# A change to a kernel

A Trainium2 kernel in Tile for eight cores. Each change is traced through the code before it is run; then its result is given, and at the end why.

## The inputs

From the reference program:

~~~python
kernel_name = 'mk_adj_preln_d2_adj_r2_103d2d'
_drawn_inputs = setup_float32
def setup_float32(seed: int=0):
    np.random.seed(seed)
    _w = jnp.asarray
    def _rec_inputs():
        import jax
        import jax.numpy as jnp
        _gk = jax.random.key(0)
        x = -0.000929 + 1 * jax.random.normal(jax.random.fold_in(_gk, 1), (4096, 128), jnp.float32)
        _w = (1.0 + jnp.arange(4096, dtype=jnp.float32)) ** (-0.5)
        _w = _w / _w.mean()
        _pij = jnp.clip(0.000976562 * _w[:, None] * _w[None, :], 0.0, 1.0)
        _a = jax.random.uniform(jax.random.fold_in(_gk, 2), (4096, 4096)) < _pij
        _a = jnp.logical_or(_a, jnp.eye(4096, dtype=bool))
        _af = _a.astype(jnp.float32)
        adj = _af
        return (x, adj)
    x, adj = _rec_inputs()
    def _L0_gnn_setup():
        import jax, jax.numpy as jnp
        import numpy as np
        N = 4096
        D = 128
        EDGE_P = 0.005
        key = jax.random.key(0)
        kx, ka, kb = jax.random.split(key, 3)
        x = jax.random.normal(kx, (N, D), dtype=jnp.float32)
        adj = (jax.random.uniform(ka, (N, N)) < EDGE_P).astype(jnp.float32)
        adj = jnp.maximum(adj, jnp.eye(N, dtype=jnp.float32))
        beta = jax.random.uniform(kb, (1,), dtype=jnp.float32)
        return {'x': x, 'adj': adj, 'beta': beta}
    _L0_gnn_all = _L0_gnn_setup()
    _L0_gnn_in = {k: v for k, v in _L0_gnn_all.items() if k in ('beta',)}
    del _L0_gnn_all
    def _L1_gnn_setup():
        import jax, jax.numpy as jnp
        import numpy as np
        key = jax.random.key(0)
        k1, k2, k3, k4 = jax.random.split(key, 4)
        n, in_dim, out_dim = (8192, 128, 128)
        h = jax.random.normal(k1, (n, in_dim), dtype=jnp.float32)
        adj = jax.random.uniform(k2, (n, n), dtype=jnp.float32)
        W_self = jax.random.normal(k3, (in_dim, out_dim), dtype=jnp.float32) * (1.0 / np.sqrt(in_dim))
        W_neigh = jax.random.normal(k4, (in_dim, out_dim), dtype=jnp.float32) * (1.0 / np.sqrt(in_dim))
        return {'h': h, 'adj': adj, 'W_self': W_self, 'W_neigh': W_neigh}
    _L1_gnn_all = _L1_gnn_setup()
    _L1_gnn_in = {k: v for k, v in _L1_gnn_all.items() if k in ('W_self', 'W_neigh')}
    del _L1_gnn_all
    return {'x': x, 'adj': adj, 'L0_gnn_beta': _L0_gnn_in['beta'], 'L1_gnn_W_self': _L1_gnn_in['W_self'], 'L1_gnn_W_neigh': _L1_gnn_in['W_neigh']}
def setup_float32(seed=0):
    import zlib
    import numpy as np
    out = dict(_drawn_inputs(seed))
    spreads = {}
    factors = {}
    for name, (base, spread) in spreads.items():
        noise = np.random.default_rng([zlib.crc32(name.encode()), seed]).standard_normal(out[name].shape)
        drawn = base * np.exp(spread * noise) if base else spread * noise
        out[name] = jnp.asarray(drawn.astype(out[name].dtype))
    for name, factor in factors.items():
        out[name] = (out[name] * factor).astype(out[name].dtype)
    return out
def setup_inputs():
    return {k: jnp.asarray(v).astype(jnp.bfloat16) for k, v in setup_float32(0).items()}
~~~

## The kernel

This version passes the check below.

~~~python
from concourse import mybir
import concourse.bass as bass
from concourse.masks import make_identity
A = mybir.ActivationFunctionType
O = mybir.AluOpType
E = mybir.EngineType
BF = mybir.dt.bfloat16
F32 = mybir.dt.float32
I32 = mybir.dt.int32
BETA_SAFE = 30.0
ORDER = """
T.0.0 S.1:A S.0:B T.0.1 X.1 S.5:D S.2:C X.0 M.1:dve S.3:A X.2 S.6:B M.0:pool X.3 PV.1 M.2:dve X.5 S.11:A
M.3:pool PV.0 X.6 S.7:D T.1.1 X.11 S.8:B PV.2 X.7 T.1.0 PV.3 S.4:A X.8 ri.0 M.7:dve M.6:pool S.12:D X.4 x1.0
S.10:B M.5:dve PV.7 X.12 st.0 PV.5 ag.0 z1.0 M.4:pool T.2.0 S.9:A X.10 tp.0:D PV.6 zt.0:act T.2.1 S.13:B X.9
gp.0:D rs.0 X.13 PV.4 T.3.0 S.14:A M.8:pool g.0:act S.15:B ri.1 X.14 M.11:dve gs.0:D x1.1 PV.11 X.15 M.10:dve
bc.0 M.14.0:pool st.1 PV.8 M.9:dve PV.10 ag.1 T.3.1 rs.1 PV.9 L.1.0.0 M.12.0:pool L.1.0.1 z1.1 M.14.1:dve
L.0.0.0 tp.1:B L.0.0.1 M.12.1:dve zt.1:act PV.14 M.15.1:dve M.13.1:pool ri.2 M.15.0:dve gp.1:B PV.12 g.1:act
x1.2 M.13.0:dve PV.15 bc.1 st.2 base.0 PV.13 ag.2 z1.2 rs.2 L.2.0.0 ri.3 L.2.0.1 x1.3 tp.2:B L.3.0.0 st.3
zt.2:act L.3.0.1 ag.3 L.2.1.0 z1.3 rs.3 gp.2:D L.2.1.1 g.2:dve tp.3:B L.3.1.0 zt.3:dve L.3.1.1 bc.2 gs.2:D
gp.3:B L.1.1.0 base.2 g.3:act L.1.1.1 L.0.1.0 bc.3 L.0.1.1 gs.3:D gs.1:B base.3 L.0.2.0 base.1 L.1.2.0 L.0.2.1
L.1.2.1 L.0.3.0 L.0.3.1 L.1.3.0 rd.0 L.1.3.1 f.0 L.2.2.0 rd.1 L.2.2.1 send.0 L.2.3.0 f.1 L.2.3.1 send.1 L.3.2.0
rd.2 L.3.2.1 f.2 L.3.3.0 L.3.3.1 send.2 rd.3 f.3 send.3
""".split()
def input_shard_spec():
    rows = (("core_a", "core_b", "hbm"), None)
    return {"x": rows, "adj": rows}
def kernel(tc, ins, outs):
    nc = tc.nc
    x, adj, beta = ins["x"], ins["adj"], ins["L0_gnn_beta"]
    wself, wneigh = ins["L1_gnn_W_self"], ins["L1_gnn_W_neigh"]
    out = outs[0]
    groups = [list(range(8))]
    xv = x.rearrange("(p s) d -> p s d", s=4)
    av = adj.rearrange("(kp j s) (kq c) -> s kq j kp c", kp=4, j=32, s=4, kq=4)
    ov = out.rearrange("(r p b t) d -> b p r (t d)", r=8, p=128, b=2, t=2)
    with tc.sbuf_pool(name="const", bufs=1) as cp, \
            tc.psum_pool(name="psum", bufs=1) as pp:
        def ct(shape, dt, name):
            return cp.tile(shape, dt, name=name)
        def bank(shape, dt, place, name):
            return pp.tile(shape, dt, name=name, offset=2048 * (2 * "ABCD".index(place[0]) + int(place[1])))
        def scores(tile):
            return bank([128, 2, 512], F32, tile + "0", "scores")
        xo = ct([128, 4, 128], BF, "xo")
        ident = ct([128, 128], BF, "ident")
        ws, wn = ct([128, 128], BF, "ws"), ct([128, 128], BF, "wn")
        bt, btf = ct([128, 1], BF, "bt"), ct([128, 1], F32, "btf")
        araw = [ct([128, 4, 1024], BF, f"araw{s}") for s in range(4)]
        aT = [ct([128, 8, 2, 128, 2], BF, f"aT{s}") for s in range(4)]
        es = [ct([128, 4, 128, 2], BF, f"e{i}") for i in range(16)]
        pts = [ct([128, 4, 128, 2], BF, f"pt{i}") for i in range(16)]
        mine_h = [ct([128, 2, 130], BF, f"mine_h{b}") for b in range(2)]
        mine_t = [ct([128, 128], BF, f"mine_t{s}") for s in range(4)]
        hq = ct([128, 4, 128], BF, "hq")
        every_h = [ct([128, 8, 2, 130], BF, f"every_h{b}") for b in range(2)]
        every_t = [ct([128, 8, 128], BF, f"every_t{s}") for s in range(4)]
        mine_g = [ct([128, 130], BF, f"mine_g{s}") for s in range(4)]
        every_g = [ct([128, 8, 130], BF, f"every_g{s}") for s in range(4)]
        mine_f = [ct([128, 128], BF, f"mine_f{s}") for s in range(4)]
        every_f = [ct([128, 8, 2, 128], BF, f"every_f{b}") for b in range(2)]
        again_g = [ct([128, 8, 128], BF, f"again_g{s}") for s in range(4)]
        again_f = [ct([128, 8, 128], BF, f"again_f{s}") for s in range(4)]
        st = ct([128, 4, 6], F32, "st")
        mv = ct([128, 4, 2], F32, "mv")
        z0 = ct([128, 4, 128], BF, "z0")
        sq = ct([128, 4, 128], BF, "sq")
        s2 = ct([128, 4], F32, "s2")
        rn = ct([128, 4], F32, "rn")
        rh = ct([128, 4], F32, "rh")
        hn = ct([128, 4, 128], BF, "hn")
        junk = ct([128, 512], BF, "junk")
        tiny, neghalf = ct([128, 2], F32, "tiny"), ct([128, 1], F32, "neghalf")
        je = ct([128, 1], F32, "je")
        bsq, flag = ct([128, 1], F32, "bsq"), ct([128, 1], I32, "flag")
        nc.vector.memset(junk[:], 0.0)
        nc.vector.memset(je[:], 0.0)
        with tc.collective(replica_groups=groups, sems=16,
                           shared_outs=[t[:] for t in every_h + every_t + every_g + every_f + again_g + again_f]) as cc, \
                tc.manual_schedule(engines={E.PE, E.Activation, E.DVE, E.Pool, E.SP}):
            def bcast(dst, src, k, pat, **sizes):
                cc.remote_dma_broadcast_einops(dst[:], src[:], remote_sem=cc.sems[k], repeat=pat, sizes=sizes or None)
                cc.wait_inc(cc.sems[k], 16, acquire=[dst[:]])
                return cc.last_trigger
            def load_adj(s, kq, kp0=0, kp1=4):
                return nc.sync.dma_start(
                    out=araw[s][kq * 32:(kq + 1) * 32, kp0:kp1],
                    in_=av[s, kq, :, kp0:kp1])
            def behind(load, trigger):
                tc.add_manual_dep(load.ins, trigger.ins.name,
                                  mybir.DependencyInfo(mybir.DependencyClass.Sync, mybir.DependencyReason.DATA),
                                  reason="order of transfers")
            nc.scalar.dma_start(out=bt[:], in_=beta[:].partition_broadcast(128))
            nc.sync.dma_start(out=xo[:], in_=xv)
            for kq in range(4):
                load_adj(0, kq)
            load_adj(1, 0)
            nc.sync.dma_start(out=wn[:], in_=wneigh[:, :])
            nc.sync.dma_start(out=ws[:], in_=wself[:, :])
            nc.scalar.activation(je[:], je[:], A.Sqrt)
            make_identity(nc, ident[:])
            nc.gpsimd.memset(tiny[:, 0:1], 1e-12)
            nc.gpsimd.memset(tiny[:, 1:2], 1e-5)
            nc.gpsimd.memset(neghalf[:], -0.5)
            for b in range(2):
                nc.gpsimd.memset(mine_h[b][:, :, 128:130], 1.0)
            for s in range(4):
                nc.gpsimd.memset(mine_g[s][:, 128:130], 1.0)
            def warmup(n):
                warm = scores("A")
                for i in range(n):
                    nc.tensor.matmul(warm[:, i % 2, :], junk[:, 0:128], junk[:], start=True, stop=True)
            def stat(s):
                nc.vector.bn_stats(st[:, s, :], xo[:, s, :])
            def aggr(s):
                nc.vector.bn_aggr(mv[:, s, :], st[:, s, :])
            def zero(s):
                nc.vector.tensor_scalar(z0[:, s, :], xo[:, s, :], mv[:, s, 0:1], 0.0, op0=O.subtract, op1=O.max)
            def square(s):
                nc.scalar.activation(sq[:, s, :], z0[:, s, :], A.Square, accum_out=s2[:, s:s + 1])
            def ssum(s0, s1):
                nc.vector.scalar_tensor_tensor(rn[:, s0:s1], mv[:, s0:s1, 1], 1e-7, s2[:, s0:s1],
                                               op0=O.mult, op1=O.add)
            def root(s0, s1):
                nc.scalar.activation(rn[:, s0:s1], rn[:, s0:s1], A.Sqrt, bias=tiny[:, 0:1])
            def recip(s0, s1):
                nc.vector.reciprocal(rn[:, s0:s1], rn[:, s0:s1])
            tps = [bank([128, 128], BF, ("C0", "D0", "C1", "D1")[s], "tps") for s in range(4)]
            def norm(s):
                scaled = nc.vector.tensor_scalar(hn[:, s, :], z0[:, s, :], rn[:, s:s + 1], None, op0=O.mult)
                nc.tensor.transpose(tps[s][:], hn[:, s, :], ident[:])
                return scaled
            def give(s):
                nc.vector.tensor_copy(mine_t[s][:], tps[s][:])
                return bcast(every_t[s], mine_t[s], s, "R p f -> S p R f")
            def value(s, eng):
                return eng.tensor_scalar(mine_h[s // 2][:, s % 2, 0:128], z0[:, s, :], rh[:, s:s + 1], None, op0=O.mult)
            def query(s):
                nc.scalar.activation(hq[:, s], mine_t[s][:], A.Copy, scale=btf[:, 0:1])
            stat(0), stat(1), aggr(0), aggr(1), zero(0), zero(1)
            square(0), square(1)
            stat(2), stat(3)
            ssum(0, 1), root(0, 1)
            aggr(2), aggr(3)
            ssum(1, 2), root(1, 2)
            zero(2)
            nc.vector.tensor_copy(btf[:], bt[:])
            recip(0, 1)
            zero(3)
            square(2), square(3)
            warmup(11)
            norm(0)
            recip(1, 2), norm(1)
            ssum(2, 4), root(2, 4)
            give(0)
            give(1)
            nc.scalar.activation(rh[:], mv[:, :, 1], A.Sqrt, bias=tiny[:, 1:2])
            query(0)
            warmup(3)
            query(1)
            nc.scalar.activation(je[:], je[:], A.Exp)
            recip(2, 4), norm(2)
            nc.vector.reciprocal(rh[:], rh[:])
            last_hn = norm(3)
            value(0, nc.vector)
            give(2)
            value(1, nc.vector)
            give(3)
            warmup(4)
            query(2), query(3)
            nc.gpsimd.tensor_tensor(bsq[:], btf[:], btf[:], op=O.mult)
            nc.gpsimd.tensor_scalar(flag[:], bsq[:], BETA_SAFE * BETA_SAFE, None, op0=O.is_gt)
            bcast(every_h[0], mine_h[0], 4, "R (j a) t f -> S (R j) a t f", a=8)
            behind(load_adj(1, 1), last_hn)
            load_adj(1, 2), load_adj(1, 3)
            value(2, nc.gpsimd)
            behind(load_adj(2, 0), value(3, nc.gpsimd))
            bcast(every_h[1], mine_h[1], 5, "R (j a) t f -> S (R j) a t f", a=8)
            for kq in range(1, 4):
                load_adj(2, kq)
            for hf in range(2):
                for kq in range(4):
                    load_adj(3, kq, 2 * hf, 2 * hf + 2)
            def T(s, hf):
                nc.vector.transpose(
                    aT[s][:].rearrange("p r b q t -> p (r b) (q t)").bitcast(F32).rearrange(
                        "p m (kp j) -> p kp m j", j=32)[:, 2 * hf:2 * hf + 2],
                    araw[s][:, 2 * hf:2 * hf + 2, :].bitcast(F32).rearrange("p kp (j m) -> p kp m j", m=16))
            sps, accs, agg = {}, {}, {}
            keys_t = [every_t[s][:].rearrange("d r (j a) -> d a (r j)", a=8) for s in range(4)]
            def S(i, tile):
                s, c = divmod(i, 4)
                b, r0 = c // 2, (c % 2) * 4
                sps[i] = sp = scores(tile)[:].rearrange("p a (m t q) -> p (a m) t q", t=2, q=128)
                for rr in range(4):
                    for par in range(2):
                        nc.tensor.matmul(sp[:, rr, par, :], keys_t[2 * b + par][:, r0 + rr], hq[:, s, :],
                                         start=True, stop=True)
            def X(i):
                nc.scalar.activation(es[i][:].rearrange("p m q t -> p m t q"), sps[i], A.Exp)
            def M(i, *where):
                *hf, eng = where
                q0, q1 = (64 * hf[0], 64 * hf[0] + 64) if hf else (0, 128)
                s, c = divmod(i, 4)
                b, r0 = c // 2, (c % 2) * 4
                eng.tensor_tensor(pts[i][:, :, q0:q1], es[i][:, :, q0:q1], aT[s][:, r0:r0 + 4, b, q0:q1], op=O.mult)
            done = [0] * 4
            def PV(i):
                s, c = divmod(i, 4)
                b, r0 = c // 2, (c % 2) * 4
                if s not in accs:
                    accs[s] = bank([128, 129], F32, f"C{s % 2}", "acc")
                for rr in range(4):
                    for par in range(2):
                        nc.tensor.matmul(accs[s][:], pts[i][:, rr, :, par], every_h[b][:, r0 + rr, par, 0:129],
                                         start=(done[s] == 0), stop=(done[s] == 31))
                        done[s] += 1
            ri = [ct([128, 1], F32, f"ri{s}") for s in range(4)]
            x1 = [ct([128, 128], F32, f"x1_{s}") for s in range(4)]
            st1 = [ct([128, 6], F32, f"st1_{s}") for s in range(4)]
            mv1 = [ct([128, 2], F32, f"mv1_{s}") for s in range(4)]
            z1 = [ct([128, 128], BF, f"z1_{s}") for s in range(4)]
            z1t = [ct([128, 128], BF, f"z1t_{s}") for s in range(4)]
            rs = [ct([128, 1], F32, f"rs{s}") for s in range(4)]
            base = [ct([128, 128], F32, f"base{s}") for s in range(4)]
            rd = [ct([128, 1], F32, f"rd{s}") for s in range(4)]
            tp1, gp, gs = {}, {}, {}
            summed = [0] * 4
            def flip(s, tile):
                tp1[s] = bank([128, 128], BF, tile + "0", "tp1")
                nc.tensor.transpose(tp1[s][:], z1[s][:], ident[:])
            def project(dst, s, w, tile):
                dst[s] = bank([128, 128], F32, tile + "0", "proj")
                nc.tensor.matmul(dst[s][:], z1t[s][:], w[:], start=True, stop=True)
            def evac(s, eng):
                if eng is nc.scalar:
                    eng.copy(z1t[s][:], tp1[s][:])
                else:
                    eng.tensor_copy(z1t[s][:], tp1[s][:])
            def scale_g(s, eng):
                if eng is nc.scalar:
                    eng.activation(mine_g[s][:, 0:128], gp[s][:], A.Copy, scale=rs[s][:, 0:1])
                else:
                    eng.tensor_scalar(mine_g[s][:, 0:128], gp[s][:], rs[s][:, 0:1], None, op0=O.mult)
            def power(s):
                nc.gpsimd.tensor_scalar(rs[s][:], mv1[s][:, 1:2], 1e-5, None, op0=O.add)
                nc.gpsimd.tensor_tensor(rs[s][:], rs[s][:], neghalf[:], op=O.pow)
            def L1(s, sl, hf):
                if s not in agg:
                    agg[s] = bank([128, 129], F32, ("D1", "A0", "A1", "B1")[s], "agg")
                for r in range(4 * hf, 4 * hf + 4):
                    nc.tensor.matmul(agg[s][:], aT[s][:, r, sl // 2, :, sl % 2], every_g[sl][:, r, 0:129],
                                     start=(summed[s] == 0), stop=(summed[s] == 31))
                    summed[s] += 1
            V = nc.vector
            engines = {"dve": V, "pool": nc.gpsimd, "act": nc.scalar}
            def x_one(s):
                V.scalar_tensor_tensor(x1[s][:], accs[s][:, 0:128], ri[s][:, 0:1], xo[:, s, :], op0=O.mult, op1=O.add)
            def z_one(s):
                V.tensor_scalar(z1[s][:], x1[s][:], mv1[s][:, 0:1], 0.0, op0=O.subtract, op1=O.max)
            def own_part(s):
                V.scalar_tensor_tensor(base[s][:], gs[s][:], rs[s][:, 0:1], x1[s][:], op0=O.mult, op1=O.add)
            def degree(s):
                V.tensor_scalar(rd[s][:], agg[s][:, 128:129], 1.0, None, op0=O.max)
                V.reciprocal(rd[s][:], rd[s][:])
            def final(s):
                V.scalar_tensor_tensor(mine_f[s][:], agg[s][:, 0:128], rd[s][:, 0:1], base[s][:], op0=O.mult, op1=O.add)
            def send(s):
                dst = every_f[s // 2][:, :, s % 2, :]
                cc.remote_dma_broadcast_einops(dst, mine_f[s][:], remote_sem=cc.sems[10 + s], repeat="R p f -> S p R f")
                cc.wait_inc(cc.sems[10 + s], 16, acquire=[dst])
            steps = {
                "T": T, "S": S, "X": X, "PV": PV, "L": L1, "M": M,
                "ri": lambda s: V.reciprocal(ri[s][:], accs[s][:, 128:129]),
                "x1": x_one,
                "st": lambda s: V.bn_stats(st1[s][:], x1[s][:]),
                "ag": lambda s: V.bn_aggr(mv1[s][:], st1[s][:]),
                "z1": z_one, "rs": power, "tp": flip, "zt": evac,
                "gp": lambda s, tile: project(gp, s, wn, tile),
                "g": scale_g,
                "bc": lambda s: bcast(every_g[s], mine_g[s], 6 + s, "R (j a) f -> S (R j) a f", a=8),
                "gs": lambda s, tile: project(gs, s, ws, tile),
                "base": own_part, "rd": degree, "f": final, "send": send,
            }
            def shifted():
                rows = adj.rearrange("(p s) n -> s p n", s=4)
                anat = araw[0][:].rearrange("p a c -> p (a c)")
                sm = [araw[1 + h][:].rearrange("p a c -> p (a c)").bitcast(F32) for h in range(2)]
                pq = araw[3][:].rearrange("p a c -> p (a c)")
                turned = [pts[i][:].rearrange("p m q t -> p (m q t)").rearrange("p (r q) -> p r q", q=128)
                          for i in range(4)]
                zt, zq = ct([128, 128], BF, "zt"), ct([128, 128], BF, "zq")
                mx, den, col = ct([128, 2], F32, "mx"), ct([128, 2], F32, "den"), ct([128, 1], F32, "col")
                res = [ct([128, 128], F32, f"res{s}") for s in range(4)]
                own_g = [ct([128, 128], BF, f"own_g{s}") for s in range(4)]
                own_f = [ct([128, 128], BF, f"own_f{s}") for s in range(4)]
                def weigh(acc, src, rhs):
                    for k in range(4):
                        tp = bank([128, 8, 128], BF, "D0", "turn")
                        for r in range(8):
                            nc.tensor.transpose(tp[:, r, :], src[:, k, r], ident[:])
                        V.tensor_copy(turned[k], tp[:])
                        for r in range(8):
                            nc.tensor.matmul(acc[:], turned[k][:, r, :], rhs(k, r),
                                             start=(k == 0 and r == 0), stop=(k == 3 and r == 7))
                for s in range(4):
                    nc.sync.dma_start(out=anat, in_=rows[s])
                    for h in range(2):
                        V.tensor_scalar(sm[h].rearrange("q (k m) -> q k m", k=2),
                                        anat.rearrange("q (m k) -> q k m", k=4)[:, 2 * h:2 * h + 2],
                                        1.0, 1e9, op0=O.subtract, op1=O.mult)
                    for k in range(4):
                        ps = scores("AB"[k % 2])
                        for i in range(2):
                            nc.tensor.matmul(ps[:, i, :], hq[:, s],
                                             every_t[k][:, 4 * i:4 * i + 4, :].rearrange("p r d -> p (r d)"),
                                             start=True, stop=True)
                        part = sm[k // 2][:, 1024 * (k % 2):1024 * (k % 2) + 1024]
                        V.tensor_tensor(part, part, ps[:].rearrange("p i c -> p (i c)"), op=O.add)
                    for h in range(2):
                        V.tensor_reduce(mx[:, h:h + 1], sm[h], axis=mybir.AxisListType.X, op=O.max)
                    V.tensor_tensor(col[:], mx[:, 0:1], mx[:, 1:2], op=O.max)
                    V.tensor_scalar(col[:], col[:], -1.0, None, op0=O.mult)
                    for h in range(2):
                        nc.scalar.activation(pq[:, 2048 * h:2048 * h + 2048], sm[h], A.Exp, bias=col[:, 0:1],
                                             accum_out=den[:, h:h + 1])
                    att = bank([128, 128], F32, "C0", "att")
                    weigh(att, pq.rearrange("q (k m a) -> q k a m", k=4, a=8),
                          lambda k, r: every_h[k // 2][:, r, k % 2, 0:128])
                    V.tensor_tensor(col[:], den[:, 0:1], den[:, 1:2], op=O.add)
                    V.reciprocal(col[:], col[:])
                    V.scalar_tensor_tensor(res[s][:], att[:], col[:, 0:1], xo[:, s, :], op0=O.mult, op1=O.add)
                    V.bn_stats(st1[0][:], res[s][:])
                    V.bn_aggr(mv1[0][:], st1[0][:])
                    nc.scalar.activation(rs[0][:], mv1[0][:, 1:2], A.Sqrt, bias=tiny[:, 1:2])
                    V.reciprocal(rs[0][:], rs[0][:])
                    V.tensor_scalar(zt[:], res[s][:], mv1[0][:, 0:1], 0.0, op0=O.subtract, op1=O.max)
                    V.tensor_scalar(zt[:], zt[:], rs[0][:, 0:1], None, op0=O.mult)
                    tz = bank([128, 128], BF, "D0", "tz")
                    nc.tensor.transpose(tz[:], zt[:], ident[:])
                    V.tensor_copy(zq[:], tz[:])
                    both = bank([128, 2, 128], F32, "C1", "both")
                    nc.tensor.matmul(both[:, 0], zq[:], wn[:], start=True, stop=True)
                    nc.tensor.matmul(both[:, 1], zq[:], ws[:], start=True, stop=True)
                    V.tensor_copy(own_g[s][:], both[:, 0])
                    V.tensor_tensor(res[s][:], both[:, 1], res[s][:], op=O.add)
                    cc.remote_dma_broadcast_einops(again_g[s][:], own_g[s][:], remote_sem=cc.sems[14],
                                                   repeat="R (j a) f -> S (R j) a f", sizes={"a": 8})
                cc.wait_inc(cc.sems[14], 64, acquire=[t[:] for t in again_g])
                for s in range(4):
                    nc.sync.dma_start(out=anat, in_=rows[s])
                    V.tensor_reduce(col[:], anat, axis=mybir.AxisListType.X, op=O.add)
                    V.tensor_scalar(col[:], col[:], 1.0, None, op0=O.max)
                    V.reciprocal(col[:], col[:])
                    total = bank([128, 128], F32, "C0", "total")
                    weigh(total, anat.rearrange("q (m a k) -> q k a m", a=8, k=4), lambda k, r: again_g[k][:, r, :])
                    V.scalar_tensor_tensor(own_f[s][:], total[:], col[:, 0:1], res[s][:], op0=O.mult, op1=O.add)
                    cc.remote_dma_broadcast_einops(again_f[s][:], own_f[s][:], remote_sem=cc.sems[15],
                                                   repeat="R p f -> S p R f")
                cc.wait_inc(cc.sems[15], 64, acquire=[t[:] for t in again_f])
                for s in range(4):
                    nc.scalar.copy(every_f[s // 2][:, :, s % 2, :], again_f[s][:])
            for word in ORDER:
                step, *place = word.split(":")
                name, *at = step.split(".")
                steps[name](*map(int, at), *(engines.get(e, e) for e in place))
            unsafe = nc.values_load(flag[0:1, 0:1], engines=[E.PE, E.Activation, E.DVE, E.Pool, E.SP], min_val=0, max_val=1)
            with tc.If(unsafe > 0):
                shifted()
            for b in range(2):
                nc.sync.dma_start(out=ov[b], in_=every_f[b][:].rearrange("p r t d -> p r (t d)"))
~~~

## The check

Each version is built for the chip and then run in the instruction-level simulator with its race detector on. The run must end, and the outputs must be finite and agree with the reference within bounds. A version can fail by a data race, a semaphore race, a deadlock, NaN or inf, wrong values, a read of memory that it has not written, or a refusal by the build. The simulator fills memory that was never written with NaN and refuses most reads of bytes that still belong to an earlier tile. Tile gives a tile its slot at its first write; tiles of one tag take their slots in the order in which the code first writes them, while other ready work may be reordered; a deadlock over slots is found when the kernel is built.

## Change 1, to the kernel above

~~~diff
--- before.py
+++ after.py
@@ -9,17 +9,17 @@
 I32 = mybir.dt.int32
 BETA_SAFE = 30.0
 ORDER = """
-T.0.0 S.1:A S.0:B T.0.1 X.1 S.5:D S.2:C X.0 M.1:dve S.3:A X.2 S.6:B M.0:pool X.3 PV.1 M.2:dve X.5 S.11:A
-M.3:pool PV.0 X.6 S.7:D T.1.1 X.11 S.8:B PV.2 X.7 T.1.0 PV.3 S.4:A X.8 ri.0 M.7:dve M.6:pool S.12:D X.4 x1.0
-S.10:B M.5:dve PV.7 X.12 st.0 PV.5 ag.0 z1.0 M.4:pool T.2.0 S.9:A X.10 tp.0:D PV.6 zt.0:act T.2.1 S.13:B X.9
-gp.0:D rs.0 X.13 PV.4 T.3.0 S.14:A M.8:pool g.0:act S.15:B ri.1 X.14 M.11:dve gs.0:D x1.1 PV.11 X.15 M.10:dve
-bc.0 M.14.0:pool st.1 PV.8 M.9:dve PV.10 ag.1 T.3.1 rs.1 PV.9 L.1.0.0 M.12.0:pool L.1.0.1 z1.1 M.14.1:dve
-L.0.0.0 tp.1:B L.0.0.1 M.12.1:dve zt.1:act PV.14 M.15.1:dve M.13.1:pool ri.2 M.15.0:dve gp.1:B PV.12 g.1:act
-x1.2 M.13.0:dve PV.15 bc.1 st.2 base.0 PV.13 ag.2 z1.2 rs.2 L.2.0.0 ri.3 L.2.0.1 x1.3 tp.2:B L.3.0.0 st.3
-zt.2:act L.3.0.1 ag.3 L.2.1.0 z1.3 rs.3 gp.2:D L.2.1.1 g.2:dve tp.3:B L.3.1.0 zt.3:dve L.3.1.1 bc.2 gs.2:D
-gp.3:B L.1.1.0 base.2 g.3:act L.1.1.1 L.0.1.0 bc.3 L.0.1.1 gs.3:D gs.1:B base.3 L.0.2.0 base.1 L.1.2.0 L.0.2.1
-L.1.2.1 L.0.3.0 L.0.3.1 L.1.3.0 rd.0 L.1.3.1 f.0 L.2.2.0 rd.1 L.2.2.1 send.0 L.2.3.0 f.1 L.2.3.1 send.1 L.3.2.0
-rd.2 L.3.2.1 f.2 L.3.3.0 L.3.3.1 send.2 rd.3 f.3 send.3
+T.0.0 S.1:A T.0.1 S.0:B X.1 S.4:D S.2:C X.0 M.1:dve S.5:A X.4 S.6:B M.0:dve X.5 S.7:D X.2 T.1.0 S.3:A X.6 PV.1
+M.2:dve PV.0 T.1.1 X.3 S.10:B PV.2 X.7 M.3:dve M.5:pool S.13:A M.6:dve X.10 PV.3 M.4:dve S.15:D X.13 ri.0 S.11:B
+x1.0 M.7:pool PV.4 st.0 X.15 ag.0 S.8:A z1.0 T.2.1 X.11 PV.5 tp.0:D PV.6 zt.0:act rs.0 T.2.0 X.8 PV.7 gp.0:D
+S.9:B g.0:act ri.1 T.3.0 S.12:A M.10:pool X.9 gs.0:D x1.1 X.12 M.11:dve S.14:B st.1 X.14 bc.0 PV.11 M.8:dve
+M.9:pool PV.10 ag.1 T.3.1 PV.8 L.0.0.0 z1.1 L.2.0.0 M.14.1:dve M.12.0:pool L.0.0.1 M.14.0:dve tp.1:B PV.9
+zt.1:act M.12.1:dve M.13.1:dve PV.14 rs.1 M.13.0:dve gp.1:B PV.12 M.15.0:dve ri.2 M.15.1:dve PV.13 g.1:act x1.2
+base.0 PV.15 bc.1 st.2 L.3.0.0 ag.2 ri.3 z1.2 L.3.0.1 rs.2 x1.3 L.1.0.0 tp.2:B st.3 L.1.0.1 zt.2:act gs.1:D
+L.1.1.0 ag.3 base.1 gp.2:B rs.3 L.2.0.1 z1.3 g.2:act L.2.1.0 tp.3:D L.2.1.1 bc.2 zt.3:act gs.2:B L.1.1.1 base.2
+gp.3:D L.0.1.0 g.3:dve L.0.1.1 L.3.1.0 bc.3 gs.3:B L.3.1.1 base.3 L.1.2.0 L.1.2.1 L.2.2.0 L.0.2.0 L.0.2.1
+L.1.3.0 L.1.3.1 L.0.3.0 rd.1 L.0.3.1 f.1 L.2.2.1 rd.0 L.2.3.0 send.1 L.2.3.1 f.0 L.3.2.0 rd.2 send.0 L.3.2.1 f.2
+L.3.3.0 L.3.3.1 send.2 rd.3 f.3 send.3
 """.split()
 def input_shard_spec():
     rows = (("core_a", "core_b", "hbm"), None)
@@ -94,8 +94,6 @@
             for kq in range(4):
                 load_adj(0, kq)
             load_adj(1, 0)
-            nc.sync.dma_start(out=wn[:], in_=wneigh[:, :])
-            nc.sync.dma_start(out=ws[:], in_=wself[:, :])
             nc.scalar.activation(je[:], je[:], A.Sqrt)
             make_identity(nc, ident[:])
             nc.gpsimd.memset(tiny[:, 0:1], 1e-12)
@@ -147,36 +145,35 @@
             recip(0, 1)
             zero(3)
             square(2), square(3)
-            warmup(11)
+            warmup(10)
             norm(0)
             recip(1, 2), norm(1)
             ssum(2, 4), root(2, 4)
             give(0)
             give(1)
             nc.scalar.activation(rh[:], mv[:, :, 1], A.Sqrt, bias=tiny[:, 1:2])
-            query(0)
+            nc.scalar.activation(je[:], je[:], A.Exp)
             warmup(3)
-            query(1)
-            nc.scalar.activation(je[:], je[:], A.Exp)
+            query(0), query(1), query(2), query(3)
             recip(2, 4), norm(2)
             nc.vector.reciprocal(rh[:], rh[:])
-            last_hn = norm(3)
-            value(0, nc.vector)
+            norm(3)
+            behind(load_adj(1, 1), value(0, nc.vector))
+            load_adj(1, 2), load_adj(1, 3)
             give(2)
             value(1, nc.vector)
             give(3)
             warmup(4)
-            query(2), query(3)
+            value(2, nc.gpsimd)
+            behind(load_adj(2, 0), value(3, nc.gpsimd))
+            bcast(every_h[0], mine_h[0], 4, "R (j a) t f -> S (R j) a t f", a=8)
+            bcast(every_h[1], mine_h[1], 5, "R (j a) t f -> S (R j) a t f", a=8)
             nc.gpsimd.tensor_tensor(bsq[:], btf[:], btf[:], op=O.mult)
             nc.gpsimd.tensor_scalar(flag[:], bsq[:], BETA_SAFE * BETA_SAFE, None, op0=O.is_gt)
-            bcast(every_h[0], mine_h[0], 4, "R (j a) t f -> S (R j) a t f", a=8)
-            behind(load_adj(1, 1), last_hn)
-            load_adj(1, 2), load_adj(1, 3)
-            value(2, nc.gpsimd)
-            behind(load_adj(2, 0), value(3, nc.gpsimd))
-            bcast(every_h[1], mine_h[1], 5, "R (j a) t f -> S (R j) a t f", a=8)
             for kq in range(1, 4):
                 load_adj(2, kq)
+            nc.sync.dma_start(out=wn[:], in_=wneigh[:, :])
+            nc.sync.dma_start(out=ws[:], in_=wself[:, :])
             for hf in range(2):
                 for kq in range(4):
                     load_adj(3, kq, 2 * hf, 2 * hf + 2)
~~~

### Trace

1. The diff, hunk by hunk.
 - `ORDER` is rewritten. It affects the scores banks A to D, the accs in C0/C1, the aggs in D1/A0/A1/B1, and the projections in B0/D0.
 - The loads of `wn` and `ws` move from before the first Sqrt to after the loads `load_adj(2, 1..3)`.
 - `warmup(11)` becomes `warmup(10)`, on bank pair A.
 - The Exp on `je` moves ahead of the queries.
 - `query(0)` to `query(3)` now stand on one line after `warmup(3)`. They read `mine_t` and `btf` and write `hq`.
 - `behind(load_adj(1, 1), ...)` now hangs on `value(0, nc.vector)` instead of `last_hn`, and it comes before `give(2)`.
 - `value(2)` and `value(3)` on Pool, with `behind(load_adj(2, 0), ...)`, move ahead of both `every_h` broadcasts (semaphores 4 and 5). The `bsq`/`flag` pair follows the broadcasts.

2. The `ORDER` transposes. `T(s, hf)` writes `[:, 2 * hf:2 * hf + 2]` on the kp axis, which is a half of q for all sixteen (r, b). A full-width `M` therefore needs both halves.
 - For s=0, T.0.0 and T.0.1 precede M.1.
 - For s=1, T.1.0 and T.1.1 precede M.5, M.6, M.4 and M.7.
 - For s=2, T.2.1 and T.2.0 precede M.10.
 - For s=3, T.3.0 and T.3.1 precede M.14.1. The split masks M.12 to M.15 each appear with both halves, except M.12, whose words are `M.12.0:pool` and `M.12.1:dve`, which is also both.
 Every mask has its adjacency operand.

3. Do scores precede exps, and do the accumulations close? `X(i)` reads `sps[i]`, which is set in `S(i, tile)`. S.1 precedes X.1, S.4 precedes X.4, S.15 precedes X.15, and S.14 precedes X.14. Each PV adds 8 matmuls, so four of them give `done[s] == 32`.
 - PV.1, 0, 2, 3 come before ri.0.
 - PV.4, 5, 6, 7 come before ri.1.
 - PV.11, 10, 8, 9 come before ri.2.
 - PV.14, 12, 13, 15 come before ri.3.
 Start is raised at count 0 and stop at count 31 in each chain, so the sums close.

4. Do the fixed PSUM offsets collide? `accs[2]` takes C0 at PV.11, after x1.0 has read `accs[0]`. `accs[3]` takes C1 at PV.14, after x1.1. S.2:C uses C0/C1 and X.2 reads it before PV.1 opens `accs[0]`.
 The last A scores, S.12, are read by X.12 before L.2.0.0 (A1) and L.1.0.0 (A0). The last D scores, S.15, are read by X.15 before tp.0:D and before L.0.0.0 (D1). S.14:B is read by X.14 before tp.1:B and L.3.0.0 (B1).
 In D0, tp.0, gp.0, gs.0, gs.1, tp.3 and gp.3 follow one another, with zt.0, g.0, base.0, base.1 and zt.3 emitted between them. In B0, tp.1, gp.1, tp.2, gp.2, gs.2 and gs.3 are likewise separated by zt.1, g.1, zt.2, g.2 and base.2. Each reader stands before the next owner.

5. The layer-1 chains. Each of L.0 to L.3 over slices 0 to 3 and halves 0 and 1 is eight calls of four matmuls, 32 in all. The one open question is whether a chain starts before its gather. L.0.0.0 has `sl`=0 and follows bc.0. L.1.1.0 follows bc.1, L.2.2.0 follows bc.2, and L.1.3.0 follows bc.3. rd.1 comes after L.1.3.1, rd.0 after L.0.3.1, rd.2 after L.2.3.1, and rd.3 after L.3.3.1. Each `f` has its `base`. Nothing is missing here.

6. Weight loads. The first reader of `wn` is gp.0 and that of `ws` is gs.0, both issued from the `ORDER` loop after this block. The loads are written earlier in program order, so Tile's tracked read-after-write dependency covers them.

7. The moved queries. The line is `nc.scalar.activation(hq[:, s], mine_t[s][:], A.Copy, scale=btf[:, 0:1])`. Who writes `mine_t[s]` first? The only writer is in `give`: `nc.vector.tensor_copy(mine_t[s][:], tps[s][:])`. The trips in the new order are as follows.
 - s=0: `give(0)` precedes the query line, so the bytes are there.
 - s=1: `give(1)` precedes it too.
 - s=2: `query(2)` is issued on the query line. After it come `recip(2, 4), norm(2)`, the reciprocal of `rh`, `norm(3)`, `value(0, ...)`, and only then `give(2)`.
 - s=3: `query(3)` is issued on the same line; `give(3)` comes after `value(1, nc.vector)`.
 Before the change, `query(2), query(3)` stood after `give(3)` and `warmup(4)`, so they read written tiles.

8. Does another line fill `mine_t[2]` first? The memsets in the setup cover `junk`, `je`, `tiny`, `neghalf`, `mine_h[b][:, :, 128:130]` and `mine_g[s][:, 128:130]`. None names `mine_t`. The tiles come from `ct([128, 128], BF, f"mine_t{s}")` in a bufs=1 pool, each under its own name, and no DMA targets them.
 Could the dependency tracker reorder the query behind the copy? Dependencies follow the order of issue: a read traced first makes the later copy a write-after-read, so `give(2)` waits on `query(2)`, not the reverse. Manual scheduling includes Activation and DVE, and no printed line turns the order round.

9. What the early read gives. `query(2)` reads 128 by 128 bf16 elements that nothing has written, which the simulator holds as NaN. `hq[:, 2]` and `hq[:, 3]` would then carry NaN into S.8 to S.15, through Exp and into `es`, `pts` and the accs. The first event is the read of unwritten SBUF itself, on ScalarE, before any score is computed. This holds on every schedule that keeps program order.

10. The other moved lines. `behind(load_adj(1, 1), value(0, nc.vector))` makes SP wait on a DVE op that needs `rh` and `z0`, neither of which needs that load, so no cycle shows. `value(2)` and `value(3)` write `mine_h[1]` after `nc.vector.reciprocal(rh[:], rh[:])`, and both `every_h` broadcasts follow their values. The semaphore numbers 4 and 5 are unchanged. `flag` is still written before `values_load`. The printed lines do not show which queue carries the broadcasts.

11. Weighing. The `ORDER` rewrite, banks and loads close. The query line does not: `query(2)` and `query(3)` precede the only writes of `mine_t[2]` and `mine_t[3]`. The failure is certain rather than schedule-dependent, and is met first as a read of never-written memory. NaN downstream would follow only if that read were let through. The build could object to a tile read before its first write, which would be the same fault surfacing earlier, but no printed line shows such a check. The forecast is a failure by reading unwritten memory.

Verdict before the run: it reads memory that it has not written, or goes out of bounds (chance of passing: 3 in 100).

### Result

The version read memory that it had not written, or went out of bounds.

~~~text
concourse.bass_interp.WorkerFailure: Worker process crashed during simulation: 1 (exit code 1), 2 (exit code 1), 3 (exit code 1), 4 (exit code 1), 5 (exit code 1), 6 (exit code 1), 7 (exit code 1), 8 (exit code 1)
Worker 1 raised RuntimeError: Attempt to read data for sbuf tensor mine_t2_150 (id: 56) accessed memory that's uninitialized
(The other workers' errors are in this exception's `raised`, and on stderr.)
~~~

## Trying a fix

Step 7 found this fault. The message's `mine_t2_150` is the tile `mine_t2`, which `query(2)` reads before `give(2)` writes it; the report is worker 1's, and all eight crashed. `query(3)` has the same slip with `mine_t[3]`. Both reads must follow their gives.

~~~diff
--- before.py
+++ after.py
@@ -155,5 +155,5 @@
             nc.scalar.activation(je[:], je[:], A.Exp)
             warmup(3)
-            query(0), query(1), query(2), query(3)
+            query(0), query(1)
             recip(2, 4), norm(2)
             nc.vector.reciprocal(rh[:], rh[:])
@@ -165,4 +165,5 @@
             give(3)
             warmup(4)
+            query(2), query(3)
             value(2, nc.gpsimd)
             behind(load_adj(2, 0), value(3, nc.gpsimd))
~~~

With `query(2)` and `query(3)` after `give(3)`, both copies are traced first and the reads wait for them. S.8 to S.15 still come later. The patch adds no tile, bank or semaphore count. The remaining risk is a fault in the new `ORDER` or in the load hung on `value(0, nc.vector)`; the bank owners close when recounted, and the Pool form of that dependency already passed. Chance of passing: 92 in 100.

The patched version passed the check.

The run confirms that the two early queries were the only thing the check refused. The message names only `mine_t2`; that `query(3)` has the same fault follows from the code, and the patched version was not run on a chip. The patch cures the fault: each late query now depends on its copy. It gives up the gathering of `query(2)` and `query(3)` on the early line; right after `give(3)`, ahead of `warmup(4)`, would serve as well.

## Why change 1 failed

The rule that decides the case is that Tile takes dependencies in the order in which the code issues accesses, so a read traced before the only write of its tile waits for no write of it. The page's description of the check supplies the other half: a version fails by a read of memory that it has not written. Before the change, the place of `query(2), query(3)` below `give(3)` protected them.

A chip would be harmed too (not run): `hq[:, 2]` and `hq[:, 3]` would be copied from whatever bytes SBUF held, and S.8 to S.15 would use them.

The trace in hindsight. Step 7 decided the case, by running the four queries against the four `give` calls; step 8 closed the ways out by finding no other writer of `mine_t` and by placing the copy behind the read.

Recounted and right: eight PV matmuls per call and 32 per chain, eight `L` calls of four, S.8 to S.15 for slices 2 and 3, and the order of owners in D0 and B0.

Step 11 left open whether the build might object first; the message comes from a worker during simulation, so the build let it through. The patched version, which differs only in where two queries stand, passed, so the rewritten `ORDER`, the later `wn` and `ws` loads and the moved `behind` calls raise no fault in the simulator.

To carry over. When calls that read per-slice tiles are gathered onto one earlier line, check for each index that the call which writes that slice's tile is still issued above it; under Tile a read traced before its only write does not wait for it.
